# First spline convolution: layer-norm variances and node normalisation moved from the vector engine to the scalar engine

A Trainium2 kernel in raw Bass, reviewed for correctness before it was run.

## The reference

~~~python
import numpy as np
import jax
import jax.numpy as jnp
def _softmax(x, axis=-1):
    return jax.nn.softmax(x, axis=axis)
def _gelu(x):
    return jax.nn.gelu(x, approximate=True)
def _silu(x):
    return jax.nn.silu(x)
def _sigmoid(x):
    return jax.nn.sigmoid(x)
def _layernorm(x, axis=-1, eps=1e-05):
    m = jnp.mean(x, axis=axis, keepdims=True)
    v = jnp.var(x, axis=axis, keepdims=True)
    return (x - m) / jnp.sqrt(v + eps)
def _scatter_add(tgt, idx, src, axis=0):
    return tgt.at[idx].add(src)
def _segment_sum(src, seg, n):
    return jax.ops.segment_sum(src, seg, n)
kernel_name = 'mk_gnn_preln_d2_gnn_r64_03459a'
def setup_inputs(seed: int=0):
    np.random.seed(seed)
    _w = jnp.asarray
    def _rec_inputs():
        import jax
        import jax.numpy as jnp
        _gk = jax.random.key(seed)
        x = -0.0005121 + 1.001 * jax.random.normal(jax.random.fold_in(_gk, 1), (50000, 64), jnp.float32)
        src = jax.random.randint(jax.random.fold_in(_gk, 2), (25000,), 0, 50000, jnp.int32)
        dst = jax.random.randint(jax.random.fold_in(_gk, 3), (25000,), 0, 50000, jnp.int32)
        _o = jnp.argsort(dst, stable=True)
        src = src[_o]
        dst = dst[_o]
        edge_attr_2 = jax.random.uniform(jax.random.fold_in(_gk, 12), (25000, 2), jnp.float32, 0.0, 1)
        edge_attr_3 = 0.00117183 + 1.0004 * jax.random.normal(jax.random.fold_in(_gk, 13), (25000, 3), jnp.float32)
        return (x, src, dst, edge_attr_2, edge_attr_3)
    x, src, dst, edge_attr_2, edge_attr_3 = _rec_inputs()
    def _L0_gnn_setup():
        import jax, jax.numpy as jnp
        import numpy as np
        K = 5
        def spline_conv(x, edge_index, pseudo, W, root, bias):
            N = x.shape[0]
            src, dst = (edge_index[0], edge_index[1])
            xk = jnp.einsum('ni,kio->nko', x, W)
            v = pseudo * (K - 1)
            bot = jnp.floor(v)
            frac = v - bot
            bot = bot.astype(jnp.int32)
            msg = jnp.zeros((src.shape[0], W.shape[2]), dtype=x.dtype)
            for s0 in (0, 1):
                for s1 in (0, 1):
                    b0 = frac[:, 0] if s0 else 1.0 - frac[:, 0]
                    b1 = frac[:, 1] if s1 else 1.0 - frac[:, 1]
                    basis = b0 * b1
                    idx = jnp.clip(bot[:, 0] + s0, 0, K - 1) + K * jnp.clip(bot[:, 1] + s1, 0, K - 1)
                    msg = msg + basis[:, None] * xk[src, idx]
            agg = jax.ops.segment_max(msg, dst, num_segments=N)
            agg = jnp.where(jnp.isfinite(agg), agg, jnp.zeros_like(agg))
            return agg + x @ root + bias
        key = jax.random.key(seed)
        ks = jax.random.split(key, 8)
        N, E, C = (50000, 25000, 64)
        Cin = C
        s = 1.0 / np.sqrt(25 * Cin)
        return {'x': jax.random.normal(ks[0], (N, C), dtype=jnp.float32), 'edge_index': jax.random.randint(ks[1], (2, E), 0, N, dtype=jnp.int32), 'edge_attr': jax.random.uniform(ks[2], (E, 2), dtype=jnp.float32), 'W1': jax.random.normal(ks[3], (25, C, C), dtype=jnp.float32) * s, 'root1': jax.random.normal(ks[4], (C, C), dtype=jnp.float32) / np.sqrt(C), 'bias1': jnp.zeros((C,), dtype=jnp.float32), 'W2': jax.random.normal(ks[5], (25, C, C), dtype=jnp.float32) * s, 'root2': jax.random.normal(ks[6], (C, C), dtype=jnp.float32) / np.sqrt(C), 'bias2': jnp.zeros((C,), dtype=jnp.float32)}
    _L0_gnn_all = _L0_gnn_setup()
    _L0_gnn_in = {k: v for k, v in _L0_gnn_all.items() if k in ('W1', 'root1', 'bias1', 'W2', 'root2', 'bias2')}
    del _L0_gnn_all
    def _L1_gnn_setup():
        import jax, jax.numpy as jnp
        import numpy as np
        M = 50000
        E = 12500
        C_IN = 64
        C_OUT = 64
        DIM = 3
        RADIUS = 1.0
        EPS = 1e-05
        def layer_norm(x, g, b):
            mu = jnp.mean(x, axis=-1, keepdims=True)
            var = jnp.mean((x - mu) ** 2, axis=-1, keepdims=True)
            return (x - mu) * jax.lax.rsqrt(var + EPS) * g + b
        key = jax.random.key(seed)
        ks = jax.random.split(key, 12)
        inv = 1.0 / np.sqrt(C_OUT)
        return {'source': jax.random.randint(ks[0], (E,), 0, M), 'target': jax.random.randint(ks[1], (E,), 0, M), 'features': jax.random.normal(ks[2], (M, C_IN), dtype=jnp.float32), 'hood_coords': jax.random.normal(ks[3], (E, DIM), dtype=jnp.float32), 'Wd1': jax.random.normal(ks[4], (DIM, C_OUT), dtype=jnp.float32) / np.sqrt(DIM), 'bd1': jnp.zeros((C_OUT,), jnp.float32), 'g1': jnp.ones((C_OUT,), jnp.float32), 'b1': jnp.zeros((C_OUT,), jnp.float32), 'Wd2': jax.random.normal(ks[5], (C_OUT, C_OUT), dtype=jnp.float32) * inv, 'bd2': jnp.zeros((C_OUT,), jnp.float32), 'g2': jnp.ones((C_OUT,), jnp.float32), 'b2': jnp.zeros((C_OUT,), jnp.float32), 'W1': jax.random.normal(ks[6], (C_IN, C_OUT), dtype=jnp.float32) / np.sqrt(C_IN), 'W2': jax.random.normal(ks[7], (C_IN, C_OUT), dtype=jnp.float32) / np.sqrt(C_IN), 'W3': jax.random.normal(ks[8], (C_IN, C_OUT), dtype=jnp.float32) / np.sqrt(C_IN)}
    _L1_gnn_all = _L1_gnn_setup()
    _L1_gnn_in = {k: v for k, v in _L1_gnn_all.items() if k in ('Wd1', 'bd1', 'g1', 'b1', 'Wd2', 'bd2', 'g2', 'b2', 'W1', 'W2', 'W3')}
    del _L1_gnn_all
    return {'x': x, 'src': src, 'dst': dst, 'edge_attr_2': edge_attr_2, 'edge_attr_3': edge_attr_3, 'L0_gnn_W1': _L0_gnn_in['W1'], 'L0_gnn_root1': _L0_gnn_in['root1'], 'L0_gnn_bias1': _L0_gnn_in['bias1'], 'L0_gnn_W2': _L0_gnn_in['W2'], 'L0_gnn_root2': _L0_gnn_in['root2'], 'L0_gnn_bias2': _L0_gnn_in['bias2'], 'L1_gnn_Wd1': _L1_gnn_in['Wd1'], 'L1_gnn_bd1': _L1_gnn_in['bd1'], 'L1_gnn_g1': _L1_gnn_in['g1'], 'L1_gnn_b1': _L1_gnn_in['b1'], 'L1_gnn_Wd2': _L1_gnn_in['Wd2'], 'L1_gnn_bd2': _L1_gnn_in['bd2'], 'L1_gnn_g2': _L1_gnn_in['g2'], 'L1_gnn_b2': _L1_gnn_in['b2'], 'L1_gnn_W1': _L1_gnn_in['W1'], 'L1_gnn_W2': _L1_gnn_in['W2'], 'L1_gnn_W3': _L1_gnn_in['W3']}
def reference(x, src, dst, edge_attr_2, edge_attr_3, L0_gnn_W1, L0_gnn_root1, L0_gnn_bias1, L0_gnn_W2, L0_gnn_root2, L0_gnn_bias2, L1_gnn_Wd1, L1_gnn_bd1, L1_gnn_g1, L1_gnn_b1, L1_gnn_Wd2, L1_gnn_bd2, L1_gnn_g2, L1_gnn_b2, L1_gnn_W1, L1_gnn_W2, L1_gnn_W3):
    import jax
    import jax.numpy as jnp
    def _L0_gnn_ref(x, edge_index, edge_attr, W1, root1, bias1, W2, root2, bias2):
        import jax, jax.numpy as jnp
        import numpy as np
        K = 5
        def spline_conv(x, edge_index, pseudo, W, root, bias):
            N = x.shape[0]
            src, dst = (edge_index[0], edge_index[1])
            xk = jnp.einsum('ni,kio->nko', x, W)
            v = pseudo * (K - 1)
            bot = jnp.floor(v)
            frac = v - bot
            bot = bot.astype(jnp.int32)
            msg = jnp.zeros((src.shape[0], W.shape[2]), dtype=x.dtype)
            for s0 in (0, 1):
                for s1 in (0, 1):
                    b0 = frac[:, 0] if s0 else 1.0 - frac[:, 0]
                    b1 = frac[:, 1] if s1 else 1.0 - frac[:, 1]
                    basis = b0 * b1
                    idx = jnp.clip(bot[:, 0] + s0, 0, K - 1) + K * jnp.clip(bot[:, 1] + s1, 0, K - 1)
                    msg = msg + basis[:, None] * xk[src, idx]
            agg = jax.ops.segment_max(msg, dst, num_segments=N)
            agg = jnp.where(jnp.isfinite(agg), agg, jnp.zeros_like(agg))
            return agg + x @ root + bias
        h = jax.nn.relu(spline_conv(x, edge_index, edge_attr, W1, root1, bias1))
        out = spline_conv(h, edge_index, edge_attr, W2, root2, bias2)
        return out
    def _L1_gnn_ref(source, target, features, hood_coords, Wd1, bd1, g1, b1, Wd2, bd2, g2, b2, W1, W2, W3):
        import jax, jax.numpy as jnp
        import numpy as np
        M = 50000
        E = 12500
        C_IN = 64
        C_OUT = 64
        DIM = 3
        RADIUS = 1.0
        EPS = 1e-05
        def layer_norm(x, g, b):
            mu = jnp.mean(x, axis=-1, keepdims=True)
            var = jnp.mean((x - mu) ** 2, axis=-1, keepdims=True)
            return (x - mu) * jax.lax.rsqrt(var + EPS) * g + b
        m = features.shape[0]
        x = hood_coords / RADIUS
        d = jax.nn.gelu(layer_norm(x @ Wd1 + bd1, g1, b1), approximate=False)
        d = jax.nn.gelu(layer_norm(d @ Wd2 + bd2, g2, b2), approximate=False)
        w1 = features @ W1
        w2 = features @ W2
        w3 = features @ W3
        logits = w1[target] - w2[source] + d
        seg_max = jax.ops.segment_max(logits, target, num_segments=m)
        seg_max = jnp.where(jnp.isfinite(seg_max), seg_max, 0.0)
        e = jnp.exp(logits - seg_max[target])
        denom = jax.ops.segment_sum(e, target, num_segments=m)
        a = e / denom[target]
        out = jax.ops.segment_sum(a * (w3[source] + d), target, num_segments=m)
        return out
    edge_index = jnp.stack([src, dst])
    h = jnp.maximum(_layernorm(x, axis=-1), 0.0)
    x = x + _L0_gnn_ref(h, edge_index, edge_attr_2, L0_gnn_W1, L0_gnn_root1, L0_gnn_bias1, L0_gnn_W2, L0_gnn_root2, L0_gnn_bias2)
    h = jnp.maximum(_layernorm(x, axis=-1), 0.0)
    x = x + _L1_gnn_ref(src, dst, h, edge_attr_3, L1_gnn_Wd1, L1_gnn_bd1, L1_gnn_g1, L1_gnn_b1, L1_gnn_Wd2, L1_gnn_bd2, L1_gnn_g2, L1_gnn_b2, L1_gnn_W1, L1_gnn_W2, L1_gnn_W3)
    return x
_drawn_inputs = setup_inputs
def setup_inputs(seed=0):
    import zlib
    import numpy as np
    out = dict(_drawn_inputs(seed))
    spreads = {'L0_gnn_bias1': (0.0, 0.1),
     'L0_gnn_bias2': (0.0, 0.1),
     'L1_gnn_bd1': (0.0, 0.1),
     'L1_gnn_g1': (1.0, 0.2),
     'L1_gnn_b1': (0.0, 0.1),
     'L1_gnn_bd2': (0.0, 0.1),
     'L1_gnn_g2': (1.0, 0.2),
     'L1_gnn_b2': (0.0, 0.1)}
    factors = {}
    for name, (base, spread) in spreads.items():
        noise = np.random.default_rng([zlib.crc32(name.encode()), seed]).standard_normal(out[name].shape)
        drawn = base * np.exp(spread * noise) if base else spread * noise
        out[name] = jnp.asarray(drawn.astype(out[name].dtype))
    for name, factor in factors.items():
        out[name] = (out[name] * factor).astype(out[name].dtype)
    return out
~~~

## The kernel before

This version passed the check below.

Parts that the change does not touch are left out, as marked.

~~~python
from contextlib import ExitStack
import concourse.bass as bass
from concourse import mybir
F32 = mybir.dt.float32
BF16 = mybir.dt.bfloat16
I32 = mybir.dt.int32
ALU = mybir.AluOpType
ACT = mybir.ActivationFunctionType
AX = mybir.AxisListType.X
P = 128
C = 64
K = 5
TPG = 4
EG = TPG * P
NPP = 8
NG = P * NPP
KC = 3
KO = K * C
ARENA = 12800
RESTART = -(2.0 ** 127)
SKIP = 1000000.0
EPS = 1e-5
# ... lines 23 to 58 left out
def build(nc, a, out):
    E = a["src"].shape[0]
    N = a["x"].shape[0]
    EGROUPS = -(-E // EG)
    NGROUPS = -(-N // NG)
    assert EGROUPS == NGROUPS and EGROUPS % 2 == 1
    G = EGROUPS
    TILES = G * TPG
    MT = 2 * TPG
    MG = -(-TILES // MT)
    TAILP = (N - (NGROUPS - 1) * NG) // NPP
# ... lines 70 to 72 left out
    REST = E % P
    with ExitStack() as ctx:
        def sb(name, shape, dt=F32):
            return ctx.enter_context(nc.sbuf_tensor(name, shape, dt))
        def sem(name):
            return ctx.enter_context(nc.semaphore(name))
        def pair(name):
            return [sem(name + "_even"), sem(name + "_odd")]
        def steps(name, names):
            return Steps(sem(name), names)
        def signals(prefix, names):
            return {n: steps(f"{prefix}_{n}", n) for n in names.split()}
        T1 = nc.dram_tensor("T1", (2 * N, C), F32, kind="Internal").ap()
        T2 = nc.dram_tensor("T2", (2 * N, C), F32, kind="Internal").ap()
        restart_d = nc.dram_tensor("restart_d", (TILES * P,), BF16, kind="Internal").ap()
# ... lines 88 to 109 left out
        DT = sb("DT", [P, MG * MT // 2, P])
        restart = sb("restart", [P, TILES * P], BF16)
        arena = sb("arena", [P, ARENA])
        class Arena:
            def __init__(self, start=0):
                self.at = start
            def take(self, shape, dt=F32):
                n = 1
                for d in shape[1:]:
                    n *= d
                words = n // 2 if dt == BF16 else n
                v = arena[0:shape[0], self.at:self.at + words]
                self.at += words
# ... lines 123 to 140 left out
        hat2 = first.take([P, TILES])
        mc = Arena().take([P, MG * MT, C])
        mst = sb("mst", [P, 3, MG * MT])
        e3s = [sb(f"e3s{i}", [P, MT * 4]) for i in (0, 1)]
        gath = [sb(f"gath{i}", [P, TPG, 2, 2 * C]) for i in (0, 1)]
        gidx = [sb(f"gidx{i}", [P, 2 * TPG], I32) for i in (0, 1)]
        sidx = [sb(f"sidx{i}", [P, TPG], I32) for i in (0, 1)]
        srow = [sb(f"srow{i}", [P, TPG, C]) for i in (0, 1)]
        lnc = sb("lnc", [P, 2 * TPG, C])
        lnq = sb("lnq", [P, 2 * TPG, C])
        lns = sb("lns", [P, 8, 2 * TPG])
        a0r = sb("a0r", [P, TPG, K])
        jst = sb("jst", [P, 5, TPG + NPP])
        msg = sb("msg", [P, TPG, C])
        nhT = sb("nhT", [P, 4 * P])
        nst = sb("nst", [P, 4, NPP])
        flat = [t.rearrange("p a b c -> p (a b c)") for t in gath]
        mx = [t[:, 0:MT * C] for t in flat]
        mg = [t[:, MT * C:2 * MT * C] for t in flat]
        mq = [lnc, lnq]
        e3T = [nhT[0:4 * MT, i * P:i * P + P] for i in (0, 1)]
        conv_mem = Arena()
        nx = [conv_mem.take([P, NPP, C]) for _ in (0, 1)]
        nt = [conv_mem.take([P, NPP, 2 * C]) for _ in (0, 1)]
        no = [conv_mem.take([P, NPP, C]) for _ in (0, 1)]
        nln, nq, nh = (conv_mem.take([P, NPP, C]) for _ in range(3))
        V = conv_mem.take([P, TPG, K * C])
        ZT = [conv_mem.take([P, KC, P]) for _ in (0, 1)]
        Z = [conv_mem.take([P, TPG, KC * P]) for _ in (0, 1)]
        agg = [conv_mem.take([C, EG]) for _ in (0, 1)]
        att_mem = Arena()
        x1 = [att_mem.take([P, 2 * TPG, C]) for _ in (0, 1)]
        xn = att_mem.take([P, TPG, 2 * C])
        pp, d0, lm, dm = (att_mem.take([P, EG]) for _ in range(4))
        mb = [att_mem.take([P, EG + 1]) for _ in (0, 1)]
        sums = [att_mem.take([P, EG]) for _ in (0, 1)]
        rec = att_mem.take([P, TPG, C])
        XT = [att_mem.take([P, EG]) for _ in (0, 1)]
# ... lines 179 to 187 left out
        PREP = 7
        COLS = len(turns) + 2 * K * 4
        ROW_LOADS = 16 * 19
        WEIGHTS = 16 * (2 * (K + 3) + 2 * MT + 8 + 1 + 2 * len(mcol))
        bank = [ctx.enter_context(nc.psum_tensor(f"bank{i}", [P, 512], F32)) for i in range(8)]
# ... lines 193 to 205 left out
        block = ctx.enter_context(nc.Block())
        def each(eng, step, before, after, n=G, ahead=2):
            first = 3
            pairs = (n - ahead - first) // 2
            for g in range(-before, first):
                step(Group(None, g))
# ... lines 212 to 216 left out
        def tiles_of(t, g):
            return t[:, bass.ds(g.times(TPG), TPG)]
        def half_of(g):
            return slice(g.parity * TPG, g.parity * TPG + TPG)
        m1 = signals("mlp1", "copy turn turned product square keep var")
        m2 = signals("mlp2", "norm turn gelu product keep square var")
        m3 = signals("mlp3", "norm turn gelu")
        s_mvar, s_mroot = sem("mlp_variances"), sem("mlp_roots")
        def end_of(eng, steps_, n=G):
            eng.wait_ge(steps_.sem, n * len(steps_.names))
        NEWTON = "seed " + " ".join(f"n{i}{c}" for i in range(3) for c in "abc")
        def conv_sems(n):
            s = {
                "gathered": pair(f"c{n}_gathered"), "scattered": pair(f"c{n}_scattered"),
                "nload": pair(f"c{n}_nload"), "nstore": pair(f"c{n}_nstore"),
                "z": steps(f"c{n}_z", "z0 z1 z2 z3"), "pe": steps(f"c{n}_pe", "t0 t1 m0 t2 m1 t3 m2 m3"),
                "zt": steps(f"c{n}_zt", "zt0 zt1 zt2 zt3"), "comb": steps(f"c{n}_comb", "v0 v1 v2 v3 msg"),
                "npe": steps(f"c{n}_npe", "nt nr"), "out": steps(f"c{n}_out", "out" if n == 1 else "acc out"),
                **signals(f"c{n}", "gidx sidx mt agg at row xn nts"),
            }
            if n == 1:
                s.update(signals("c1", "esum ecen esq evar nsum ncen nsq nvar a0r"))
                s["norm"] = steps("c1_norm", "mean eps " + NEWTON)
            else:
                s.update(signals("c2", "h"))
            return s
        cs = {1: conv_sems(1), 2: conv_sems(2)}
        at = {
            "gathered": pair("a_gathered"), "scattered": pair("a_scattered"),
            "gidx": steps("a_gidx", "src dst"), "x1": steps("a_x1", "dst src"),
            "norm": steps("a_norm", "mean eps " + NEWTON), "q": steps("a_q", "q1 q2"),
            "s1": steps("a_s1", "carry max lm step cut"), "exp": steps("a_exp", "p d0"),
            "s2": steps("a_s2", "pv scan"), "fin": steps("a_fin", "rec y out"),
            **signals("a", "sidx sum cen sq var xn xt xts rt"),
        }
        def scatter_done(eng, s):
# ... lines 253 to 258 left out
        def _(sp):
# ... lines 260 to 290 left out
            sp.wait_ge(s_rst, 32)
            sp.dma_start(restart[:, :], restart_d.rearrange("(a e) -> a e", a=1).broadcast_to([P, TILES * P]))\
                .then_inc(s_rsb, 16)
            sp.wait_ge(s_w, WEIGHTS)
            ZP = 80
            for T in (T1, T2):
                sp.dma_start(T.rearrange("(p r two) c -> two p r c", p=ZP, two=2)[1],
                             zero[0:ZP, :].unsqueeze(1).broadcast_to([ZP, N // ZP, C])).then_inc(s_zero, 16)
            def node_rows(view, g):
                if g.h is None and g.off == NGROUPS - 1:
                    return view[(NGROUPS - 1) * NG:N].rearrange("(p j) c -> p j c", j=NPP), TAILP
                return view[bass.ds(g.times(NG), NG)].rearrange("(p j) c -> p j c", j=NPP), P
            end_of(sp, m3["norm"], MG)
            s = cs[1]
            def step1(g):
                if (g + 2).within(G):
                    n = g + 2
                    wait(sp, s["ncen"], n - 2)
                    sp.sem_inc(sp_gate, 1)
                    rows, p = node_rows(a["x"], n)
                    sp.dma_start(nx[n.parity][0:p], rows).then_inc(s["nload"][n.parity], 16)
                if g.within(G):
                    wait(sp, s["out"], g, "out")
                    sp.sem_inc(sp_gate, 1)
                    rows, p = node_rows(T1n, g)
                    sp.dma_start(rows[:, :, 0:C], no[g.parity][0:p]).then_inc(s["nstore"][g.parity], 16)
            each(sp, step1, 2, 0, ahead=3)
            t = cs[2]
            scatter_done(sp, s)
            node_stores_done(sp, s, 16)
            def step2(g):
                if (g + 1).within(G):
                    n = g + 1
                    wait(sp, t["xn"], n - 2)
                    sp.sem_inc(sp_gate, 1)
                    wait(sp, t["out"], n - 2, "acc")
                    sp.sem_inc(sp_gate, 1)
                    rows, p = node_rows(T1n, n)
                    sp.dma_start(nt[n.parity][0:p], rows).then_inc(t["nload"][n.parity], 16)
                    rows, p = node_rows(a["x"], n)
                    sp.dma_start(nx[n.parity][0:p], rows).then_inc(t["nload"][n.parity], 16)
                if (g - 1).within(G):
                    n = g - 1
# ... lines 334 to 341 left out
        def _(pool):
# ... lines 343 to 355 left out
            def scatter(g, s, table, bound):
                for j in range(TPG):
# ... lines 358 to 361 left out
                    ).then_inc(s["scattered"][g.parity], 16)
            def conv(s, table, width, target, read, ahead):
                def step(g):
                    if (g + ahead).within(G):
# ... lines 366 to 401 left out
        def _(act):
            act.wait_ge(s_mem, 7)
            for i in (0, 1):
                W = a[f"L0_gnn_W{i + 1}"]
# ... lines 406 to 412 left out
                act.dma_start(bias[i][:, :], a[f"L0_gnn_bias{i + 1}"].rearrange("(a c) -> a c", a=1)
                              .broadcast_to([P, C])).then_inc(s_w, 16)
            for j in range(MT):
                act.dma_start(Wd1[4 * j:4 * j + 3, j, :], a["L1_gnn_Wd1"]).then_inc(s_w, 16)
# ... lines 417 to 431 left out
            def step(g):
# ... lines 433 to 443 left out
                if g.within(MG):
                    wait(act, m1["keep"], g)
                    wait(act, m1["var"], g - 2)
                    act.activation(mq[g.parity][:, :, :], mc[:, bass.ds(g.times(MT), MT), :], ACT.Square)\
                        .then_inc(m1["square"].sem, 1)
            each(act, step, 2, 0, MG)
            act.wait_ge(s_mvar, 1)
            act.activation(mst[:, 2, :], mst[:, 1, :], ACT.Sqrt).then_inc(s_mroot, 1)
            def step(g):
                if (g + 1).within(MG):
                    e = g + 1
                    wait(act, m2["turn"], e)
                    wait(act, m2["product"], e - 2)
                    act.activation(mg[e.parity], bank[e.parity][:, :], ACT.Gelu, scale=mcol["g1"][:, :],
                                   bias=mcol["b1"][:, :]).then_inc(m2["gelu"].sem, 1)
                if g.within(MG):
                    wait(act, m2["keep"], g)
                    wait(act, m2["var"], g - 2)
                    act.activation(mq[g.parity][:, :, :], mc[:, bass.ds(g.times(MT), MT), :], ACT.Square)\
                        .then_inc(m2["square"].sem, 1)
            each(act, step, 1, 0, MG)
            act.wait_ge(s_mvar, 2)
            act.activation(mst[:, 2, :], mst[:, 1, :], ACT.Sqrt).then_inc(s_mroot, 1)
            def step(g):
                wait(act, m3["turn"], g)
                act.activation(DT[:, bass.ds(g.times(MT // 2), MT // 2), :],
                               bank[4 + g.parity][:, :].rearrange("p (t e) -> p t e", e=P), ACT.Gelu,
                               scale=mcol["g2"][:, :], bias=mcol["b2"][:, :]).then_inc(m3["gelu"].sem, 1)
            each(act, step, 0, 0, MG)
            def conv(n):
                s = cs[n]
                ahead = 3 if n == 1 else 2
                def step(g):
                    if (g + ahead).within(G):
                        e = g + ahead
                        wait_fill(act, s["gathered"], e - 2, 16 * TPG)
                        act.activation(gidx[e.parity][:, 0:TPG], tiles_of(srcI, e), ACT.Copy)\
                            .then_inc(s["gidx"].sem, 1)
                    if (g - 1).within(G):
                        e = g - 1
                        wait_fill(act, s["scattered"], e - 2, 16 * TPG)
                        act.activation(sidx[e.parity][:, :], tiles_of(halfI, e), ACT.Copy)\
                            .then_inc(s["sidx"].sem, 1)
                    for j in range(TPG):
                        if g.within(G):
                            if j == 3:
                                wait(act, s["npe"], g, "nt")
                                act.activation(nhT[:, :], bank[6][:, :], ACT.Relu).then_inc(s["nts"].sem, 1)
                            wait(act, s["pe"], g, f"t{j}")
                            act.activation(ZT[j % 2][:, :, :], bank[j % 2][:, 0:KC * P], ACT.Relu)\
                                .then_inc(s["zt"].sem, 1)
                    if n == 1 and (g + 2).within(G):
                        wait(act, s["ecen"], g + 2)
                        wait(act, s["evar"], g + 1)
                        act.activation(lnq[:, 0:TPG, :], lnc[:, half_of(g), :], ACT.Square)\
                            .then_inc(s["esq"].sem, 1)
                    if n == 1 and (g + 1).within(G):
                        wait(act, s["ncen"], g + 1)
                        wait(act, s["nvar"], g)
                        act.activation(nq[:, :, :], nln[:, :, :], ACT.Square).then_inc(s["nsq"].sem, 1)
                    if (g - 1).within(G):
                        e = g - 1
                        wait(act, s["at"], e)
                        act.activation(srow[e.parity][:, :, :], bank[5][:, 0:TPG * C], ACT.Copy)\
                            .then_inc(s["row"].sem, 1)
                each(act, step, ahead, 1, ahead=ahead)
            conv(1)
            conv(2)
            def step(g):
                if (g - 1).within(G):
                    e = g - 1
                    wait_fill(act, at["scattered"], e - 2, 16 * TPG)
                    act.activation(sidx[e.parity][:, :], tiles_of(outI, e), ACT.Copy).then_inc(at["sidx"].sem, 1)
                if (g + 1).within(G):
                    wait(act, at["cen"], g + 1)
                    wait(act, at["var"], g)
                    act.activation(lnq[:, :, :], lnc[:, :, :], ACT.Square).then_inc(at["sq"].sem, 1)
                if (g + 3).within(G):
                    e = g + 3
# ... lines 523 to 532 left out
                if (g + 1).within(G):
                    e = g + 1
                    wait(act, at["xt"], e)
                    wait(act, at["q"], e - 2, "q2")
                    act.activation(XT[e.parity][:, :], bank[e.parity][:, :], ACT.Relu).then_inc(at["xts"].sem, 1)
            each(act, step, 3, 1, ahead=3)
        @block.tensor
        def _(pe):
# ... lines 541 to 565 left out
            def turn_chunk(g, s, b):
                wait(pe, s["norm"], g)
                wait(pe, s["gelu"], g - 2)
                for q in range(MT // 2):
# ... lines 570 to 584 left out
            def conv(n):
# ... lines 586 to 607 left out
                def step(g):
# ... lines 609 to 620 left out
                    if g.within(G):
                        turn_z(g, 2)
                        product(g, 1)
                        wait(pe, s["xn"], g)
                        wait(pe, s["nts"], g - 1)
                        pe.sem_inc(pe_gate, 1)
                        for q in range(4):
                            tr = pe.transpose(bank[6][:, q * P:q * P + P],
                                              nh[:, 2 * q:2 * q + 2, :].rearrange("p t c -> p (t c)"), ident[:, :])
                        tr.then_inc(s["npe"].sem, 1)
                        turn_z(g, 3)
                        product(g, 2)
                        wait(pe, s["nts"], g)
                        wait(pe, s["out"], g - 1, "out" if n == 1 else "acc")
                        for q in range(4):
                            mm = pe.matmul(bank[7][:, q * P:q * P + P], nhT[:, q * P:q * P + P], root[n - 1][:, :],
                                           start=True, stop=True)
                        mm.then_inc(s["npe"].sem, 1)
                        product(g, 3)
                    if (g - 1).within(G):
# ... lines 641 to 651 left out
            def step(g):
# ... lines 653 to 659 left out
                if (g + 1).within(G):
# ... lines 661 to 663 left out
                    for b, _, reader, name in products:
                        wait(pe, at[reader], e - 2, name)
                        for j in (0, 1):
                            pe.matmul(bank[b + e.parity].rearrange("p (t h e) -> p h t e", h=2, e=P)[:, j],
                                      spread[:, j, :], pairs, start=(j == 0), stop=False, skip_group_check=True)
                    wait(pe, at["xn"], e)
                    wait(pe, at["xts"], e - 2)
                    pe.sem_inc(pe_gate, 1)
# ... lines 672 to 681 left out
        def _(dve):
            V_ = nc.vector
# ... lines 684 to 693 left out
            n = 0
            def prep(ins):
                nonlocal n
                ins.then_inc(s_prep, 1)
                n += 1
            dve.wait_ge(s_rows, ROW_LOADS)
# ... lines 700 to 716 left out
            n = len(turns)
            def col(ins):
                nonlocal n
                ins.then_inc(s_col, 1)
                n += 1
                dve.wait_ge(s_col, n)
# ... lines 723 to 733 left out
            for w, p, b in ((Wd1, 4 * MT, MT), (Wd2, P, 2), (bd2, P, 1)):
                total, mean = wsum[0:p, 0, 0:b], wsum[0:p, 1, 0:b]
                V_.tensor_reduce(total, w[:, :, :], AX, ALU.add).then_inc(s_wc, 1)
                dve.wait_ge(s_wc, n + 1)
                V_.tensor_scalar(mean, total, -1.0 / C, None, ALU.mult).then_inc(s_wc, 1)
                dve.wait_ge(s_wc, n + 2)
                V_.tensor_tensor(w[:, :, :], w[:, :, :], mean.unsqueeze(2).broadcast_to([p, b, C]), ALU.add)\
# ... lines 741 to 756 left out
            def roots(s, n):
                end_of(dve, s["var"], MG)
                V_.tensor_scalar(mst[:, 1, :], mst[:, 0, :], 1.0 / C, EPS, ALU.mult, ALU.add).then_inc(s_mvar, 1)
                dve.wait_ge(s_mroot, n)
                V_.reciprocal(mst[:, 1, :], mst[:, 2, :]).then_inc(s_mem, 1)
                dve.wait_ge(s_mem, 7 + n)
            def norm(g, s):
                wait(dve, s["turn"], g - 2)
                V_.tensor_tensor(as_chunk(mx[g.parity]), chunk_of(mc, g),
                                 mst[:, 1, bass.ds(g.times(MT), MT)].unsqueeze(2).broadcast_to([P, MT, C]),
                                 ALU.mult).then_inc(s["norm"].sem, 1)
            def step(g):
                if g.within(MG):
# ... lines 770 to 777 left out
            def step(g):
                if (g + 1).within(MG):
                    norm(g + 1, m2)
                if g.within(MG):
                    wait(dve, m2["product"], g)
                    V_.tensor_tensor(chunk_of(mc, g), as_chunk(bank[2 + g.parity][:, :]),
                                     bd2[:, :, :].broadcast_to([P, MT, C]), ALU.add).then_inc(m2["keep"].sem, 1)
                if (g - 1).within(MG):
                    var(g - 1, m2)
            each(dve, step, 1, 1, MG)
            roots(m2, 2)
            each(dve, lambda g: norm(g, m3), 0, 0, MG)
            end_of(dve, m3["norm"], MG)
            V_.memset(Z[0][:, :, KO:KC * P], 0.0)
            V_.memset(Z[1][:, :, KO:KC * P], 0.0)
            V_.memset(agg[1], 0.0).then_inc(s_mem, 1)
            V_.memset(jst[:, :, :], 1.0).then_inc(s_mem, 1)
            dve.wait_ge(s_mem, 11)
            dve.wait_ge(s_rsb, 16)
            def newton(sem_, g, name, v, y, t):
                names = ["eps"] + NEWTON.split()
                wait(dve, sem_, g, names[names.index(name) - 1])
                if name == "seed":
                    ins = V_.tensor_scalar(y.bitcast(I32), v.bitcast(I32), -0.5, float(0x5F3759DF), ALU.mult, ALU.add)
                elif name[2] == "a":
                    ins = V_.tensor_tensor(t, y, y, ALU.mult)
                elif name[2] == "b":
                    ins = V_.scalar_tensor_tensor(out=t, in0=t, scalar=-0.5, in1=v, op0=ALU.mult, op1=ALU.mult)
                else:
                    ins = V_.scalar_tensor_tensor(out=y, in0=t, scalar=1.5, in1=y, op0=ALU.add, op1=ALU.mult)
                ins.then_inc(sem_.sem, 1)
            def conv(n):
                s = cs[n]
                last_newton = "n2c"
                jsum, jmean, jv, jy, jt = (jst[:, k, :] for k in range(5))
                def scaled(g):
                    wait(dve, s["norm"], g, last_newton)
                    wait(dve, s["z"], g - 1, "z3")
                    V_.tensor_tensor(a0r[:, :, :], tiles_of(A0, g),
                                     jy[:, 0:TPG].unsqueeze(2).broadcast_to([P, TPG, K]), ALU.mult)\
                        .then_inc(s["a0r"].sem, 1)
                def sum_ends(g):
                    wait_fill(dve, s["gathered"], g, 16 * TPG)
                    wait(dve, s["z"], g - 2, "z3")
                    V_.tensor_tensor(lnc[:, half_of(g), :], gath[g.parity][:, :, 0, 0:C],
                                     gath[g.parity][:, :, 0, C:2 * C], ALU.add).then_inc(s["h"].sem, 1)
                def spread_z(g, j):
                    if n == 1:
                        wait(dve, s["a0r"], g)
                        w = a0r[:, j, :]
                    else:
                        wait(dve, s["h"], g)
                        w = A0[:, bass.ds(g.times(TPG, j), 1), :].rearrange("p t k -> p (t k)")
                    wait(dve, s["pe"], g - 2, f"t{j}")
                    i = g.parity * TPG + j
                    V_.tensor_tensor(Z[g.parity][:, j, 0:KO].rearrange("p (k c) -> p k c", c=C),
                                     lnc[:, i:i + 1, :].broadcast_to([P, K, C]),
                                     w.unsqueeze(2).broadcast_to([P, K, C]), ALU.mult).then_inc(s["z"].sem, 1)
                def scan(g):
                    wait(dve, s["mt"], g)
# ... lines 838 to 842 left out
                def weigh(g, j):
                    wait(dve, s["pe"], g, f"m{j}")
                    wait(dve, s["comb"], g - 1, "msg")
                    V_.tensor_tensor(V[:, j].rearrange("p (k o) -> p k o", o=C),
                                     bank[2 + j % 2][:, 0:KO].rearrange("p (k o) -> p k o", o=C),
                                     A1[:, bass.ds(g.times(TPG, j), 1), :].rearrange("p t k -> p (t k)")
                                     .unsqueeze(2).broadcast_to([P, K, C]), ALU.mult).then_inc(s["comb"].sem, 1)
                def add_knots(g):
                    wait(dve, s["comb"], g, "v3")
                    wait(dve, s["mt"], g - 1)
                    V_.tensor_reduce(msg[:, :, :], V.rearrange("p j (k o) -> p j o k", o=C), AX, ALU.add)\
                        .then_inc(s["comb"].sem, 1)
                def node_in(g):
                    if n == 1:
                        wait(dve, s["norm"], g + 1, last_newton)
                        wait(dve, s["npe"], g - 1, "nt")
                        V_.tensor_tensor(nh[:, :, :], nln[:, :, :],
                                         jy[:, TPG:].unsqueeze(2).broadcast_to([P, NPP, C]), ALU.mult)\
                            .then_inc(s["xn"].sem, 1)
                    else:
                        wait_fill(dve, s["nload"], g, 32)
                        wait(dve, s["npe"], g - 1, "nt")
                        V_.tensor_tensor(nh[:, :, :], nt[g.parity][:, :, 0:C], nt[g.parity][:, :, C:2 * C], ALU.add)\
                            .then_inc(s["xn"].sem, 1)
                def node_out(g):
                    wait(dve, s["npe"], g, "nr")
                    wait_fill(dve, s["nstore"], g - 2, 16 if n == 1 else 32)
                    r = bank[7][:, :].rearrange("p (t c) -> p t c", c=C)
                    o = no[g.parity][:, :, :]
                    if n == 2:
                        V_.tensor_tensor(o, r, nx[g.parity][:, :, :], ALU.add).then_inc(s["out"].sem, 1)
                        wait(dve, s["out"], g, "acc")
                        r = o
                    V_.tensor_tensor(o, r, bias[n - 1][:, :].unsqueeze(1).broadcast_to([P, NPP, C]), ALU.add)\
                        .then_inc(s["out"].sem, 1)
                def sums(g):
                    wait(dve, s["norm"], g - 1, "eps")
                    if g.within(G):
                        wait_fill(dve, s["gathered"], g, 16 * TPG)
                        V_.tensor_reduce(jsum[:, 0:TPG], gath[g.parity][:, :, 0, 0:C], AX, ALU.add)\
                            .then_inc(s["esum"].sem, 1)
                    if (g - 1).within(G):
                        wait_fill(dve, s["nload"], g - 1, 16)
                        V_.tensor_reduce(jsum[:, TPG:], nx[1 - g.parity][:, :, :], AX, ALU.add)\
                            .then_inc(s["nsum"].sem, 1)
                def mean(g):
                    if g.within(G):
                        wait(dve, s["esum"], g)
                    if (g - 1).within(G):
                        wait(dve, s["nsum"], g - 1)
                    wait(dve, s["ecen"], g - 1)
                    wait(dve, s["ncen"], g - 2)
                    V_.tensor_scalar(jmean, jsum, -1.0 / C, None, ALU.mult).then_inc(s["norm"].sem, 1)
                def centre_rows(g):
                    wait(dve, s["norm"], g, "mean")
                    if g.within(G):
                        wait(dve, s["z"], g - 2, "z3")
                        V_.tensor_tensor(lnc[:, half_of(g), :], gath[g.parity][:, :, 0, 0:C],
                                         jmean[:, 0:TPG].unsqueeze(2).broadcast_to([P, TPG, C]), ALU.add)\
                            .then_inc(s["ecen"].sem, 1)
                    if (g - 1).within(G):
                        wait(dve, s["xn"], g - 2)
                        V_.tensor_tensor(nln[:, :, :], nx[1 - g.parity][:, :, :],
                                         jmean[:, TPG:].unsqueeze(2).broadcast_to([P, NPP, C]), ALU.add)\
                            .then_inc(s["ncen"].sem, 1)
                def variances(g):
                    if g.within(G):
                        wait(dve, s["esq"], g)
                        V_.tensor_reduce(jsum[:, 0:TPG], lnq[:, 0:TPG, :], AX, ALU.add).then_inc(s["evar"].sem, 1)
                    if (g - 1).within(G):
                        wait(dve, s["nsq"], g - 1)
                        V_.tensor_reduce(jsum[:, TPG:], nq[:, :, :], AX, ALU.add).then_inc(s["nvar"].sem, 1)
                def plus_eps(g):
                    if g.within(G):
                        wait(dve, s["evar"], g)
                    if (g - 1).within(G):
                        wait(dve, s["nvar"], g - 1)
                    V_.tensor_scalar(jv, jsum, 1.0 / C, EPS, ALU.mult, ALU.add).then_inc(s["norm"].sem, 1)
                def step(g):
                    now, ahead = g.within(G), (g + 1).within(G)
                    e = g + 2
                    stats = n == 1 and (e.within(G) or ahead)
                    def refine(*names):
                        if stats:
                            for k in names:
                                newton(s["norm"], e, k, jv, jy, jt)
                    if now:
                        node_in(g)
                    if ahead:
                        if n == 1:
                            scaled(g + 1)
                        else:
                            sum_ends(g + 1)
                    if now:
                        weigh(g, 0)
                    if stats:
                        sums(e)
                    if ahead:
                        spread_z(g + 1, 0)
                    if stats:
                        mean(e)
                    if (g - 1).within(G):
                        scan(g - 1)
                    if now:
                        weigh(g, 1)
                    if stats:
                        centre_rows(e)
                    if ahead:
                        spread_z(g + 1, 1)
                    if now:
                        weigh(g, 2)
                    if ahead:
                        spread_z(g + 1, 2)
                    if stats:
                        variances(e)
                    if ahead:
                        spread_z(g + 1, 3)
                    if stats:
                        plus_eps(e)
                    if now:
                        weigh(g, 3)
                    refine("seed", "n0a")
                    if now:
                        add_knots(g)
                    refine("n0b", "n0c")
                    if now:
                        node_out(g)
                    refine("n1a", "n1b", "n1c", "n2a", "n2b", "n2c")
                each(dve, step, 2, 1)
            conv(1)
            conv(2)
            V_.memset(mb[1][:, EG:EG + 1], 0.0).then_inc(s_mem, 1)
            V_.memset(sums[1][:, EG - 1:EG], 0.0).then_inc(s_mem, 1)
            dve.wait_ge(s_mem, 13)
            s1, s2, fin, nm = at["s1"], at["s2"], at["fin"], at["norm"]
            asum, amean, av, ay, a_t = (lns[:, k, :] for k in range(5))
            def x1_ends(g):
                wait_fill(dve, at["gathered"], g, 32 * TPG)
                X = x1[g.parity].rearrange("p (t e) c -> p t e c", e=2)
                wait(dve, fin, g - 2, "out")
                for slot, k in ((0, 1), (1, 0)):
                    V_.tensor_tensor(X[:, :, slot, :], gath[g.parity][:, :, k, 0:C], gath[g.parity][:, :, k, C:2 * C],
                                     ALU.add).then_inc(at["x1"].sem, 1)
            def centre_ends(g):
                wait(dve, at["x1"], g, "src")
                wait(dve, nm, g - 1, "eps")
                V_.tensor_reduce(asum, x1[g.parity], AX, ALU.add).then_inc(at["sum"].sem, 1)
                wait(dve, at["sum"], g)
                V_.tensor_scalar(amean, asum, -1.0 / C, None, ALU.mult).then_inc(nm.sem, 1)
                wait(dve, nm, g, "mean")
                wait(dve, at["xn"], g - 1)
                V_.tensor_tensor(lnc[:, :, :], x1[g.parity], amean.unsqueeze(2).broadcast_to([P, 2 * TPG, C]),
                                 ALU.add).then_inc(at["cen"].sem, 1)
            def variance(g):
                wait(dve, at["sq"], g)
                V_.tensor_reduce(asum, lnq[:, :, :], AX, ALU.add).then_inc(at["var"].sem, 1)
            def plus_eps(g):
                wait(dve, at["var"], g)
                V_.tensor_scalar(av, asum, 1.0 / C, EPS, ALU.mult, ALU.add).then_inc(nm.sem, 1)
            def normalise(g):
                wait(dve, nm, g, "n2c")
                wait(dve, at["xt"], g - 1)
                V_.tensor_tensor(xn.rearrange("p t (e c) -> p (t e) c", e=2), lnc[:, :, :],
                                 ay.unsqueeze(2).broadcast_to([P, 2 * TPG, C]), ALU.mult).then_inc(at["xn"].sem, 1)
            def cut_of(g):
                return restart[:, bass.ds(g.times(EG), EG)]
# ... lines 1009 to 1028 left out
            def weigh_values(g):
                wait(dve, at["exp"], g, "p")
                wait(dve, at["q"], g, "q2")
                V_.tensor_tensor(pp[C:P, :], pp[C:P, :], bank[4 + g.parity][C:P, :], ALU.mult).then_inc(s2.sem, 1)
            def running_sums(g):
                wait(dve, s2, g, "pv")
                wait(dve, at["exp"], g, "d0")
                wait(dve, at["rt"], g - 2)
                V_.tensor_tensor_scan(sums[g.parity][:, :], d0[:, :], pp[:, :], sums[1 - g.parity][:, EG - 1:EG],
                                      ALU.mult, ALU.add).then_inc(s2.sem, 1)
            def finish(g):
                r = bank[6 + g.parity][:, :].rearrange("p (t h c) -> p t h c", h=2, c=C)
# ... lines 1041 to 1043 left out
                wait(dve, fin, g, "rec")
                V_.tensor_tensor(rec[:, :, :], rec[:, :, :], r[:, :, 1, :], ALU.mult).then_inc(fin.sem, 1)
                wait(dve, fin, g, "y")
                wait_fill(dve, at["scattered"], g - 2, 16 * TPG)
# ... lines 1048 to 1083 left out
_INS = ["x", "src", "dst", "edge_attr_2", "edge_attr_3", "L0_gnn_W1", "L0_gnn_root1", "L0_gnn_bias1", "L0_gnn_W2",
        "L0_gnn_root2", "L0_gnn_bias2", "L1_gnn_Wd1", "L1_gnn_bd1", "L1_gnn_g1", "L1_gnn_b1", "L1_gnn_Wd2",
        "L1_gnn_bd2", "L1_gnn_g2", "L1_gnn_b2", "L1_gnn_W1", "L1_gnn_W2", "L1_gnn_W3"]
def kernel(**inputs):
# ... lines 1088 to 1093 left out
    for name in _INS:
        v = _np.ascontiguousarray(inputs[name])
        arrays[f"in_{name}_dram"] = v
        args[name] = nc.dram_tensor(f"in_{name}_dram", v.shape, _mybir.dt.from_np(v.dtype), kind="ExternalInput").ap()
    shape = arrays["in_x_dram"].shape
    out = nc.dram_tensor("out_0_dram", shape, _mybir.dt.float32, kind="ExternalOutput").ap()
# ... lines 1100 to 1103 left out
~~~

## The change

The change takes work off the vector engine in the first convolution. The scalar engine's Square activations now return the sum of squares through `accum_out`, so the two variance reductions go away. Centring and scaling of the node rows become one Relu activation per row slot, with `jy` as scale and a new `jshift` (minus mean times reciprocal root) as bias. The semaphores are regrouped to match: `ncen`, `evar` and `nvar` go, `nshift` arrives, and `xn` in the first convolution is now raised by the scalar engine.

~~~diff
--- before.py
+++ after.py
@@ -149,9 +149,9 @@
         lnc = sb("lnc", [P, 2 * TPG, C])
         lnq = sb("lnq", [P, 2 * TPG, C])
         lns = sb("lns", [P, 8, 2 * TPG])
         a0r = sb("a0r", [P, TPG, K])
-        jst = sb("jst", [P, 5, TPG + NPP])
+        jst = sb("jst", [P, 7, TPG + NPP])
         msg = sb("msg", [P, TPG, C])
         nhT = sb("nhT", [P, 4 * P])
         nst = sb("nst", [P, 4, NPP])
         flat = [t.rearrange("p a b c -> p (a b c)") for t in gath]
@@ -234,9 +234,9 @@
                 "npe": steps(f"c{n}_npe", "nt nr"), "out": steps(f"c{n}_out", "out" if n == 1 else "acc out"),
                 **signals(f"c{n}", "gidx sidx mt agg at row xn nts"),
             }
             if n == 1:
-                s.update(signals("c1", "esum ecen esq evar nsum ncen nsq nvar a0r"))
+                s.update(signals("c1", "esum ecen esq nsum nsq a0r nshift"))
                 s["norm"] = steps("c1_norm", "mean eps " + NEWTON)
             else:
                 s.update(signals("c2", "h"))
             return s
@@ -304,9 +304,9 @@
             s = cs[1]
             def step1(g):
                 if (g + 2).within(G):
                     n = g + 2
-                    wait(sp, s["ncen"], n - 2)
+                    wait(sp, s["xn"], n - 2)
                     sp.sem_inc(sp_gate, 1)
                     rows, p = node_rows(a["x"], n)
                     sp.dma_start(nx[n.parity][0:p], rows).then_inc(s["nload"][n.parity], 16)
                 if g.within(G):
@@ -485,23 +485,39 @@
                         act.activation(sidx[e.parity][:, :], tiles_of(halfI, e), ACT.Copy)\
                             .then_inc(s["sidx"].sem, 1)
                     for j in range(TPG):
                         if g.within(G):
+                            if n == 1 and j == 2:
+                                wait(act, s["nshift"], g)
+                                wait(act, s["npe"], g - 1, "nt")
+                                for i in range(NPP):
+                                    ins = act.activation(nh[:, i, :], nx[g.parity][:, i, :], ACT.Relu,
+                                                         scale=jst[:, 3, TPG + i:TPG + i + 1],
+                                                         bias=jst[:, 6, TPG + i:TPG + i + 1])
+                                ins.then_inc(s["xn"].sem, 1)
                             if j == 3:
                                 wait(act, s["npe"], g, "nt")
                                 act.activation(nhT[:, :], bank[6][:, :], ACT.Relu).then_inc(s["nts"].sem, 1)
                             wait(act, s["pe"], g, f"t{j}")
                             act.activation(ZT[j % 2][:, :, :], bank[j % 2][:, 0:KC * P], ACT.Relu)\
                                 .then_inc(s["zt"].sem, 1)
                     if n == 1 and (g + 2).within(G):
                         wait(act, s["ecen"], g + 2)
-                        wait(act, s["evar"], g + 1)
-                        act.activation(lnq[:, 0:TPG, :], lnc[:, half_of(g), :], ACT.Square)\
-                            .then_inc(s["esq"].sem, 1)
+                        wait(act, s["norm"], g + 1, "eps")
+                        for j in range(TPG):
+                            i = g.parity * TPG + j
+                            ins = act.activation(lnq[:, j, :], lnc[:, i, :], ACT.Square,
+                                                 accum_out=jst[:, 5, j:j + 1])
+                        ins.then_inc(s["esq"].sem, 1)
                     if n == 1 and (g + 1).within(G):
-                        wait(act, s["ncen"], g + 1)
-                        wait(act, s["nvar"], g)
-                        act.activation(nq[:, :, :], nln[:, :, :], ACT.Square).then_inc(s["nsq"].sem, 1)
+                        e = g + 1
+                        wait(act, s["norm"], g + 2, "mean")
+                        wait(act, s["norm"], g + 1, "eps")
+                        for i in range(NPP):
+                            ins = act.activation(nq[:, i, :], nx[e.parity][:, i, :], ACT.Square,
+                                                 bias=jst[:, 1, TPG + i:TPG + i + 1],
+                                                 accum_out=jst[:, 5, TPG + i:TPG + i + 1])
+                        ins.then_inc(s["nsq"].sem, 1)
                     if (g - 1).within(G):
                         e = g - 1
                         wait(act, s["at"], e)
                         act.activation(srow[e.parity][:, :, :], bank[5][:, 0:TPG * C], ACT.Copy)\
@@ -808,9 +824,9 @@
                 ins.then_inc(sem_.sem, 1)
             def conv(n):
                 s = cs[n]
                 last_newton = "n2c"
-                jsum, jmean, jv, jy, jt = (jst[:, k, :] for k in range(5))
+                jsum, jmean, jv, jy, jt, jsq, jshift = (jst[:, k, :] for k in range(7))
                 def scaled(g):
                     wait(dve, s["norm"], g, last_newton)
                     wait(dve, s["z"], g - 1, "z3")
                     V_.tensor_tensor(a0r[:, :, :], tiles_of(A0, g),
@@ -852,19 +868,12 @@
                     wait(dve, s["mt"], g - 1)
                     V_.tensor_reduce(msg[:, :, :], V.rearrange("p j (k o) -> p j o k", o=C), AX, ALU.add)\
                         .then_inc(s["comb"].sem, 1)
                 def node_in(g):
-                    if n == 1:
-                        wait(dve, s["norm"], g + 1, last_newton)
-                        wait(dve, s["npe"], g - 1, "nt")
-                        V_.tensor_tensor(nh[:, :, :], nln[:, :, :],
-                                         jy[:, TPG:].unsqueeze(2).broadcast_to([P, NPP, C]), ALU.mult)\
-                            .then_inc(s["xn"].sem, 1)
-                    else:
-                        wait_fill(dve, s["nload"], g, 32)
-                        wait(dve, s["npe"], g - 1, "nt")
-                        V_.tensor_tensor(nh[:, :, :], nt[g.parity][:, :, 0:C], nt[g.parity][:, :, C:2 * C], ALU.add)\
-                            .then_inc(s["xn"].sem, 1)
+                    wait_fill(dve, s["nload"], g, 32)
+                    wait(dve, s["npe"], g - 1, "nt")
+                    V_.tensor_tensor(nh[:, :, :], nt[g.parity][:, :, 0:C], nt[g.parity][:, :, C:2 * C], ALU.add)\
+                        .then_inc(s["xn"].sem, 1)
                 def node_out(g):
                     wait(dve, s["npe"], g, "nr")
                     wait_fill(dve, s["nstore"], g - 2, 16 if n == 1 else 32)
                     r = bank[7][:, :].rearrange("p (t c) -> p t c", c=C)
@@ -875,9 +884,9 @@
                         r = o
                     V_.tensor_tensor(o, r, bias[n - 1][:, :].unsqueeze(1).broadcast_to([P, NPP, C]), ALU.add)\
                         .then_inc(s["out"].sem, 1)
                 def sums(g):
-                    wait(dve, s["norm"], g - 1, "eps")
+                    wait(dve, s["norm"], g - 1, "mean")
                     if g.within(G):
                         wait_fill(dve, s["gathered"], g, 16 * TPG)
                         V_.tensor_reduce(jsum[:, 0:TPG], gath[g.parity][:, :, 0, 0:C], AX, ALU.add)\
                             .then_inc(s["esum"].sem, 1)
@@ -890,44 +899,40 @@
                         wait(dve, s["esum"], g)
                     if (g - 1).within(G):
                         wait(dve, s["nsum"], g - 1)
                     wait(dve, s["ecen"], g - 1)
-                    wait(dve, s["ncen"], g - 2)
+                    wait(dve, s["nsq"], g - 2)
+                    wait(dve, s["nshift"], g - 2)
                     V_.tensor_scalar(jmean, jsum, -1.0 / C, None, ALU.mult).then_inc(s["norm"].sem, 1)
                 def centre_rows(g):
-                    wait(dve, s["norm"], g, "mean")
                     if g.within(G):
+                        wait(dve, s["norm"], g, "mean")
                         wait(dve, s["z"], g - 2, "z3")
                         V_.tensor_tensor(lnc[:, half_of(g), :], gath[g.parity][:, :, 0, 0:C],
                                          jmean[:, 0:TPG].unsqueeze(2).broadcast_to([P, TPG, C]), ALU.add)\
                             .then_inc(s["ecen"].sem, 1)
-                    if (g - 1).within(G):
-                        wait(dve, s["xn"], g - 2)
-                        V_.tensor_tensor(nln[:, :, :], nx[1 - g.parity][:, :, :],
-                                         jmean[:, TPG:].unsqueeze(2).broadcast_to([P, NPP, C]), ALU.add)\
-                            .then_inc(s["ncen"].sem, 1)
-                def variances(g):
+                def plus_eps(g):
                     if g.within(G):
                         wait(dve, s["esq"], g)
-                        V_.tensor_reduce(jsum[:, 0:TPG], lnq[:, 0:TPG, :], AX, ALU.add).then_inc(s["evar"].sem, 1)
                     if (g - 1).within(G):
                         wait(dve, s["nsq"], g - 1)
-                        V_.tensor_reduce(jsum[:, TPG:], nq[:, :, :], AX, ALU.add).then_inc(s["nvar"].sem, 1)
-                def plus_eps(g):
-                    if g.within(G):
-                        wait(dve, s["evar"], g)
-                    if (g - 1).within(G):
-                        wait(dve, s["nvar"], g - 1)
-                    V_.tensor_scalar(jv, jsum, 1.0 / C, EPS, ALU.mult, ALU.add).then_inc(s["norm"].sem, 1)
+                    V_.tensor_scalar(jv, jsq, 1.0 / C, EPS, ALU.mult, ALU.add).then_inc(s["norm"].sem, 1)
+                def node_shift(g):
+                    wait(dve, s["norm"], g + 1, last_newton)
+                    wait(dve, s["xn"], g - 1)
+                    V_.tensor_tensor(jshift[:, TPG:], jmean[:, TPG:], jy[:, TPG:], ALU.mult)\
+                        .then_inc(s["nshift"].sem, 1)
                 def step(g):
                     now, ahead = g.within(G), (g + 1).within(G)
                     e = g + 2
                     stats = n == 1 and (e.within(G) or ahead)
                     def refine(*names):
                         if stats:
                             for k in names:
+                                if k == "seed":
+                                    wait(dve, s["xn"], g)
                                 newton(s["norm"], e, k, jv, jy, jt)
-                    if now:
+                    if n == 2 and now:
                         node_in(g)
                     if ahead:
                         if n == 1:
                             scaled(g + 1)
@@ -952,10 +957,8 @@
                     if now:
                         weigh(g, 2)
                     if ahead:
                         spread_z(g + 1, 2)
-                    if stats:
-                        variances(e)
                     if ahead:
                         spread_z(g + 1, 3)
                     if stats:
                         plus_eps(e)
@@ -967,8 +970,10 @@
                     refine("n0b", "n0c")
                     if now:
                         node_out(g)
                     refine("n1a", "n1b", "n1c", "n2a", "n2b", "n2c")
+                    if n == 1 and ahead:
+                        node_shift(g + 1)
                 each(dve, step, 2, 1)
             conv(1)
             conv(2)
             V_.memset(mb[1][:, EG:EG + 1], 0.0).then_inc(s_mem, 1)
~~~

## The check

The check is the build for the chip, then a run in the instruction-level simulator with its race detector on. The run must end, and the outputs must be finite and agree with the reference within bounds. The ways it can end:

A. it passes
B. a data race: two accesses to the same memory (SBUF, PSUM or DRAM) that nothing orders, a PSUM bank conflict among them
C. a semaphore race: a wait that different increments can meet, or an increment or clear that is not ordered with a wait and can change what the wait sees
D. deadlock or hang: instructions wait on each other for ever, whether the build finds the cycle, the simulator stops, or the run times out
E. NaN or inf turns up in an output or on the way
F. wrong values: finite, but they differ from the reference by more than the check allows
G. a read of memory that was never written or still holds another tile's data, or an access out of bounds
H. the build refuses the kernel: no space, an operand or instruction that the hardware rules do not allow, or a check of the builder such as low-precision accumulation
I. the chip stops the program with an error

## The review, before the run

G is 49. Statistics group e covers edge group e and node group e-1. The vector engine runs it in step g = e-2, for e = 0..49, giving 50 × 12 `norm` increments.

**Rows of `jst`, the riskiest area.** The memset to 1.0 covers all seven rows, so `jsq[:, TPG:]` at e = 0 is finite.
- `jsq`: the scalar engine writes it after `wait(act, s["norm"], g + 1, "eps")`. That is the previous `plus_eps`, its only reader. `plus_eps(e)` waits `esq` e and `nsq` e-1. At e = 49 the edge columns are stale but finite and unused.
- `jmean`: its readers are `centre_rows`, the node Square's bias and `node_shift`. `mean(e)` waits `ecen` e-1, `nsq` e-2 and `nshift` e-2. These are exactly the readers of statistics group e-1.
- `jy`: node group g uses statistics group g+1. The next overwrite is the seed of e = g+2 in step g, behind `wait(dve, s["xn"], g)`. `scaled`'s read is closed by the `a0r` wait in `spread_z`, and `node_shift`'s by `nshift` in `mean`.
- `jshift`: `node_shift(g)` waits `norm` g+1 `n2c` and `xn` g-1, so the earlier Relu has finished reading.
- `jsum`: only `mean` reads it now, so waiting for `norm` e-1 "mean" in `sums` is sufficient.

Row numbers agree on both engines: 1 mean, 3 reciprocal root, 5 squares, 6 shift.

**`nx`.** Three readers remain: `sums`, the node Square and the Relu. The load of n waits `xn` n-2. The Relu follows `nsq` n-2 on the same engine and follows `nsum` through `nshift`, so all three are covered. The scalar engine sees loaded rows because `norm` "mean" lies behind `nsum`, which lies behind `nload`. For the second convolution's first loads, the sync engine has already waited for `out` 48, which lies behind `npe`, `nt` and `xn` 48.

**`nh`, `lnq`, `nq`, `lnc`.** The Relu waits `npe` g-1 "nt", the tensor engine's last read of `nh`. The second convolution's vector write of `nh` comes after `node_out(48)`, which waited "nr". Rewrites of `lnq` and `nq` are ordered through `plus_eps`. For `lnc`, `centre_rows(e)` follows `plus_eps(e-2)`, which waited `esq`.

**Signals on the last of several activations.** Only the last of four or eight activations increments. The passing kernel already relies on this: the two `Z` memsets are covered by the increment on the following `agg[1]` memset.

**Deadlock.** Scalar step g at j = 2 waits `nshift` g, from the end of vector step g-1, and `npe` g-1.
- Vector step g-1 needs from the scalar engine nothing past its step g-1 (`esq` g+1, `nsq` g, `xn` g-1, `nts` g-1 and the `zt` signals of g-1).
- The tensor engine reaches its `xn` wait after t2 and m1, which need only zt0, zt1 and earlier vector work. The scalar engine then emits zt2, and j = 3 waits "nt".
- Vector step g waits `xn` g only at the seed, after `plus_eps`. Scalar step g up to j = 2 needs nothing from that step.
- The load of `nx` for g+2 needs `xn` g and is first used in vector step g+1.

At the start, step -1 gives `nsq` 0 and then `nshift` 0. At the end, g = 47 runs e = 49 and `node_shift(48)`. `nsq` 48 waits `norm` 49 "mean", which exists.

**Counts.** `xn`, `nsq` and `nshift` each rise 49 times from one engine. No visible wait on a removed signal is left.

**Numerics.** Square(x - mean), summed along the row, divided by 64, plus eps is still the two-pass variance. The Relu gives x·r - mean·r; the later Relu into `nhT` is idempotent. The Trainium skill's activation-table page says the accumulator output adds fp32 results along the free dimension. Each call covers one 64-wide row, so the sum is right if each instruction starts fresh.

**Space and operands.** `jst` grows by 96 bytes per partition. Scale and bias are `[P,1]` fp32 columns. The 22 partitions not loaded in the last group hold older finite rows.

Least trusted: `accum_out` on the scalar engine, namely its reset per instruction and the increment covering its write. The hidden pool and tensor sections, which could still name a removed signal, come next.

A 0.82, B 0.06, C 0.01, D 0.03, E 0.01, F 0.03, G 0.01, H 0.03, I 0.00

Forecast: A

## The result

The version passed the check.

## Which parts matter

Each of these was run through the same check:

- the change without its part at lines 856 to 879 (from `if n == 1:`) of the kernel before: passed the check

## Why

The check ran the whole change to its end with finite outputs inside the bounds and no race reported. So the waits that replaced `ncen`, `evar` and `nvar` are enough in the simulator. The places below carried most risk.

**The `nx` buffers.** The centred copy in `nln` is gone, so the scalar engine reads the raw rows twice: in the Square of its step n-3 for node group n-2, and in the Relu of its step n-2. The load of group n into the same buffer now has `wait(sp, s["xn"], n - 2)`. That signal comes from the last Relu, which follows the Square on the same engine. Had this wait named `nsq`, the load could have overwritten rows the Relu still needed (not run).

**Which statistics a node group uses.** Node group e belongs to statistics group e+1. The node Square waits `wait(act, s["norm"], g + 2, "mean")` for e = g+1, which is the right group. The Relu of group g waits `nshift` g, and `node_shift(g)` waits `wait(dve, s["norm"], g + 1, last_newton)`. For most groups the earlier `wait(act, s["ecen"], g + 2)` also orders the Square's bias read after that mean. At g = 47 there is no such edge group, and with the "mean" wait one group earlier no visible wait would order the last node group's bias read after its mean (not run).

**Rows of `jst`.**
- `jmean` is rewritten only after `ecen` e-1, `nsq` e-2 and `nshift` e-2, which are its three readers.
- `jsq` is rewritten after `norm` g+1 "eps", the step that read it.
- The seed overwrites `jy` after `wait(dve, s["xn"], g)`. The code also orders this another way: `weigh(g, 3)` precedes the seed and waits "m3", which the tensor engine issues after its own wait for `xn` g.

**Place of the Relu on the scalar engine.** In code order the scalar engine emits the Relu at j = 2, before its j = 3 wait for "nt". The tensor engine waits `xn` g before the transposes that raise "nt". The Relu's own waits are for `nshift` g, from vector step g-1, and "nt" of g-1; neither needs `xn` g. Had it been emitted after the j = 3 wait, the scalar engine would wait for "nt" while the tensor engine waited for `xn` (not run).

**Numbers.** `jmean` is minus the mean, so `jshift` = -mean·r and the Relu computes x·r - mean·r. The second Relu, into `nhT`, changes nothing. The variance is still the sum of squares of centred values over 64, plus `EPS`. Row 5 of `jst` starts at 1.0 and is written again for every group. Had `accum_out` added to the old content, the sums would have grown trip by trip; the passing values speak against that.

**The run with a part left out.** Lines 856 to 879 hold the deletion of the `n == 1` branch in `node_in` and the change of the wait in `sums` from "eps" to "mean". Without them the kernel also passed. The restored branch is dead code, since the step calls `node_in` only under `if n == 2 and now:`. The restored "eps" wait is stronger and names an instruction the vector engine issued a step earlier. So that part is neither needed nor harmful: with `plus_eps` reading `jsq`, `mean` is the only reader of `jsum`.

**Not settled.** No run weakens any of the new waits, so which of them are necessary is known only by reading. Some are covered twice: `plus_eps(e-1)` already waits `nsq` e-2 before `mean(e)`, and the scalar engine's own j = 3 wait of the step before already covers the Relu's wait on `npe` g-1. The sections left out of the listing were tested only as part of the whole.

## On a chip

A simulator pass does not show that, on a chip, the increment on the last of four or eight activations also covers the accumulator writes of the earlier ones; the code increments only on the last, and nothing shown measures this case. The Trainium skill's VectorE page reports a ScalarE accumulator output read stale by a next operation with no semaphore, so a run on a chip should compare the variances directly.

## The review in hindsight

The review forecast A and was right. What decided it was the list of readers for each row of `jst` and for `nx`, each matched to a named wait, together with the placing of the Relu at j = 2 ahead of the wait for "nt".

Its remark that `sums` needs only "mean" agrees with both runs: the weaker wait passes, and so does the stronger one.

One step is inexact: "Vector step g waits `xn` g only at the seed, after `plus_eps`." In code order `weigh(g, 2)` comes earlier and waits "m2", which the tensor engine issues after its own wait for `xn` g. So the vector engine depends on `xn` g before `plus_eps`. `node_shift(g + 1)`, at the end of vector step g, waits `xn` g as well. The conclusion holds, because the Relu of group g needs nothing from vector step g. Following the tensor engine's order past its `xn` wait would have shown this, and also that the `xn` wait at the seed is covered already.

The review left open whether `accum_out` starts fresh in each instruction. The passing values support that it does, in the simulator.

## What to carry to other kernels

When an intermediate copy is dropped and the raw buffer is read directly, list its readers again and check that the refill is ordered after each of them, on every engine; the `nx` load waits for `xn`, which is itself ordered after the other two readers. When a producer moves to another engine, place its new instruction against that engine's waits in code order and check that none of the waits before it depends on what it produces. When a sum gets its own row, list the readers of the old row again: a wait may be relaxed there, as it was in `sums`.
